# A change to a kernel

A Trainium2 kernel in raw Bass. Each change is traced through the code before it is run; then its result is given, and at the end why.

## The inputs

From the reference program:

~~~python
kernel_name = 'mk_hybrid_d1_jaxref_r8_f1d7cb'
~~~

The reference program's inputs, by name, type and shape:

~~~text
L0_attn_a_hidden_states: float32 [1, 2048, 256]
L0_attn_a_Wq: float32 [256, 384]
L0_attn_a_Wk: float32 [256, 384]
L0_attn_a_Wv: float32 [256, 384]
L0_attn_a_Wa: float32 [256, 6]
L0_attn_a_Wb: float32 [256, 6]
L0_attn_a_Wg: float32 [256, 384]
L0_attn_a_Wo: float32 [384, 256]
L0_attn_a_conv_q: float32 [384, 4]
L0_attn_a_conv_k: float32 [384, 4]
L0_attn_a_conv_v: float32 [384, 4]
L0_attn_a_rms_w: float32 [64]
L0_attn_b_Wq: float32 [256, 256]
L0_attn_b_Wkv: float32 [256, 64]
L0_attn_b_Wk: float32 [64, 256]
L0_attn_b_Wv: float32 [64, 256]
L0_attn_b_Wo: float32 [256, 256]
L0_ffn_gate_up_proj: float32 [8, 352, 256]
L0_ffn_down_proj: float32 [8, 256, 176]
L0_ffn_router_w: float32 [8, 256]
~~~

## The kernel

This version passes the check below. Parts that the changes do not touch are left out, as marked.

~~~python
from contextlib import ExitStack
import numpy as np
import concourse.bass as bass
from concourse import mybir
P = 128
F32 = mybir.dt.float32
F32R = mybir.dt.float32r
BF16 = mybir.dt.bfloat16
I32 = mybir.dt.int32
U32 = mybir.dt.uint32
ALU = mybir.AluOpType
ACT = mybir.ActivationFunctionType
AX = mybir.AxisListType
T, D = 2048, 256
KD = D // P
CH = 512
NCH = T // CH
TPC = CH // P
PAD = 4
EPS = 1e-5
HA, HV, TAPS = 6, 64, 4
# ... lines 22 to 26 left out
HB, HD = 16, 16
LAT = 64
PERSIST = 16
WIN = PERSIST + 2 * P
HG = HB // 2
STK = 3 * HD
# ... lines 33 to 35 left out
def now(it, k=1, n=1):
    return (it + 1) * n + k
def before(it, k=1, n=1):
# ... lines 39 to 65 left out
        def xcols(it, t0=0, n=TPC):
# ... lines 67 to 137 left out
def recurrence(nc, t, x, xn, xTh, xTl, yT, psY, bank, t0, tl, credit, tail_stats_dve, tail_xn_dve, tail_split_dve,
               tail_pool, tail_pe, tail_act, osem, ident, minus_half, m, consts_in, x_chunk):
    ctx = ExitStack()
    with ctx:
# ... lines 142 to 245 left out
        with nc.Block() as block:
            @block.sync
            def _(sp):
                def rows(c):
                    tiles = slice(c * TPC, (c + 1) * TPC)
                    sp.dma_start(x[:].rearrange("p (t d) -> p t d", d=D)[:, tiles],
                                 t["x"].rearrange("(t p) d -> p t d", p=P)[:, tiles]).then_inc(x_chunk[c], 16)
                rows(0)
                sp.dma_start(ident[:], t["ident"]).then_inc(consts_in, 16)
                for dst, src in angle_loads:
                    sp.dma_start(dst, src).then_inc(angle_in, 16)
                rows(1)
                for dst, src in value_loads:
                    sp.dma_start(dst, src).then_inc(value_in, 16)
                for dst, src in gate_loads:
                    sp.dma_start(dst, src).then_inc(gate_in, 16)
                rows(2)
                rows(3)
# ... lines 264 to 509 left out
            def _(dve):
# ... lines 511 to 536 left out
                def fold(u):
                    cols = slice(u * P, (u + 1) * P)
                    dve.wait_ge(folded, 2)
                    for dst, taps_of, src in ((kq, ck_raw, wk_raw), (qq, cq_raw, wq_raw)):
                        for k in range(KD):
                            dve.tensor_tensor(dst[:, k, :, cols], taps_of[:, :, cols],
                                              src[:, k, cols].unsqueeze(1).broadcast_to([P, TAPS, P]), ALU.mult).then_inc(folded, 1)
                    dve.wait_ge(folded, 6 + 5 * u)
                    dve.tensor_tensor(kq[:, :, :, cols], kq[:, :, :, cols], qq[:, :, :, cols], ALU.subtract).then_inc(folded, 1)
                def fold_low(u):
                    cols = slice(u * P, (u + 1) * P)
# ... lines 548 to 566 left out
                def taps(it, j):
                    for i in range(VT):
                        src = vraw[:, i, PAD - TAPS + 1 + j:PAD - TAPS + 1 + j + CH]
                        if j == 0:
                            dve.wait_ge(vg_out, now(it, i + 1, NVG))
                            dve.tensor_scalar(vconv[:, i], src, convv[:, i, 0:1], None, ALU.mult)\
                               .then_inc(tap_done, 1)
                        else:
                            dve.wait_ge(tap_done, now(it, (j - 1) * VT + i + 1, NTAP))
                            dve.scalar_tensor_tensor(vconv[:, i], src, convv[:, i, j:j + 1], vconv[:, i],
# ... lines 577 to 718 left out
        self.both = sb("both", [P, NE, TH], BF16)
# ... lines 720 to 783 left out
def pe_logits(pe, m, xTh, xTl, h, dst):
    for i in range(NTH):
        cols = slice((h * NTH + i) * P, (h * NTH + i + 1) * P)
# ... lines 787 to 797 left out
class Routing:
# ... lines 799 to 804 left out
    def take(self, src):
        dve, m = self.dve, self.m
        parts = src[:, 0:2 * NTH * NE].rearrange("p (t a e) -> p t a e", a=2, e=NE)
# ... lines 808 to 832 left out
    def take_counts(self, src):
        dve, m = self.dve, self.m
        dve.wait_ge(m.pre_ready, 2 * self.turn + self.h + 1)
        self.step(dve.tensor_copy(m.pre[:], src[:, 0:NE * NTH]))
        self.step(dve.tensor_copy(m.tot[:], src[:, NE * NTH:2 * NE * NTH]))
# ... lines 838 to 870 left out
    def shares(self):
        dve, m, h = self.dve, self.m, self.h
        mine = slice(h * NTH, (h + 1) * NTH)
# ... lines 874 to 1187 left out
def host_inputs(a):
# ... lines 1189 to 1200 left out
    for u in range(UNITS):
        for p, h in enumerate(heads_of_tile(u)):
# ... lines 1203 to 1234 left out
def attention(nc, t, routing, x, xn, xTh, xTl, stats, meanvar, vareps, rstd, minus_half, bank, sem, ident):
    NB = T // P
    NHC = NB // 2
    RING = 6
    SLOTS = HB // 2
    NQUAD = SLOTS // 2
    HV1 = HD + 1
    CG = 32
    SCALE = HD ** -0.5
    LEAD = 2
    ctx = ExitStack()
    with ctx:
# ... lines 1247 to 1254 left out
        eye8 = sb("eye8", [P, HB // 2, PERSIST], BF16)
        later = sb("later", [P, P], I32)
        lath, latl = sb("lath", [LAT, 2 * P], F32R), sb("latl", [LAT, 2 * P], F32R)
        qh, ql = sb("qh", [P, KD, 2 * P], F32R), sb("ql", [P, KD, 2 * P], F32R)
        kh, kl = sb("kh", [P, KD, 2 * P], F32R), sb("kl", [P, KD, 2 * P], F32R)
        QS = sb("QS", [P, SLOTS, RING * P], F32R)
        KS = sb("KS", [P, SLOTS, RING * P], F32R)
        KP = sb("KP", [P, SLOTS, 2 * PERSIST], F32R)
        KPT = sb("KPT", [P, SLOTS, P], F32R)
        V = sb("V", [P, RING, HB, HV1])
        VP = sb("VP", [P, NQUAD, 4 * CG])
        OT = sb("OT", [P, NQUAD * P])
        prob = sb("prob", [P, 2, 2, 2 * 2 * P])
        pp = sb("pp", [P, 2 * P])
        m = sb("m", [P, 2, SLOTS])
        mp = sb("mp", [P, 2, SLOTS])
        nm = sb("nm", [P, 2, HB])
        nmT = sb("nmT", [HB, 2, P], F32R)
        rinv = sb("rinv", [P, HB])
        on = sb("on", [P, D])
        oTh, oTl = sb("oTh", [P, KD, P], F32R), sb("oTl", [P, KD, P], F32R)
        flat = prob[:].rearrange("p a b c -> p (a b c)")
        raw = {"bkv": flat[:, 0:128].rearrange("p (k c) -> p k c", k=KD),
               "bq": flat[:, 128:640].rearrange("p (k c) -> p k c", k=KD),
               "bk": flat[0:LAT, 640:896], "bv": flat[0:LAT, 896:1152],
               "bo": flat[:, 1152:1664].rearrange("p (k c) -> p k c", k=KD)}
        psS, psT = bank[0], bank[1]
        psO, psJ = bank[2][:, 0], bank[2][:, 1]
        psY, psX = bank[3][:, 0], bank[3][:, 1]
        own_s = psS[:].rearrange("p h (i w k) -> p h i w k", i=2, w=2)
        own_t = psT[:].rearrange("p h (i w k) -> p h i w k", i=2, w=2)
        o_heads = psX.rearrange("p (h s) -> p h s", s=CG)
        w_in = {n: sem("b_in_" + n) for n in shapes}
        mask_in = sem("b_mask_in")
        wh_done, wl_done = sem("b_wh"), sem("b_wl")
        q_pads, k_pads = sem("b_q_pads"), sem("b_k_pads")
        v_ones, kp_zero, vp_zero = sem("b_v_ones"), sem("b_kp_zero"), sem("b_vp_zero")
        masks_done = sem("b_masks")
        kp_done, vp_in = sem("b_kp"), sem("b_vp_in")
        lat_ready, lath_done, latl_done = sem("b_lat"), sem("b_lath"), sem("b_latl")
        q_ready, qh_done, ql_done = sem("b_q"), sem("b_qh"), sem("b_ql")
        k_ready, kh_done, kl_done = sem("b_k"), sem("b_kh"), sem("b_kl")
        v_ready, v_done = sem("b_v"), sem("b_vdone")
        q_in, k_in = [sem("b_q_in0"), sem("b_q_in1")], [sem("b_k_in0"), sem("b_k_in1")]
        s_ready, sel_done, m_done = sem("b_s"), sem("b_sel"), sem("b_m")
        sp_ready, sp_done, nm_done = sem("b_sp"), sem("b_spdone"), sem("b_nm")
        mt_ready, nmt_done, nm_in = sem("b_mt"), sem("b_nmt"), [sem("b_nm_in0"), sem("b_nm_in1")]
        t_ready, e_done, kept = sem("b_t"), sem("b_e"), sem("b_kept")
        tp_ready, ep_done = sem("b_tp"), sem("b_ep")
        pp_zero, vp_done, pv_done, ot_done, o_ready = sem("b_pp_zero"), sem("b_vp"), sem("b_pv"), sem("b_ot"), sem("b_o")
        ri_done, on_done = sem("b_ri"), sem("b_on")
        oT_ready, oh_done, ol_done = sem("b_oT"), sem("b_oh"), sem("b_ol")
        y_ready, x_new = sem("b_y"), sem("b_x")
        st_done, mv_done = sem("b_st"), sem("b_mv")
        ve_done, rstd_done = sem("b_ve"), sem("b_rstd")
        xn_done, xT_ready, xh_done, xl_done = sem("b_xn"), sem("b_xT"), sem("b_xh"), sem("b_xl")
        def quad(n, u):
            return NQUAD * n + u
        def halves(n):
            return 96 * (n // 2 + 1)
        def ring(n):
            return slice((n % RING) * P, (n % RING + 1) * P)
        def ring2(hc):
            return slice((2 * hc % RING) * P, (2 * hc % RING + 2) * P)
        def xblk(b):
            return x[:, b * D:(b + 1) * D]
        NSTEP = NQUAD + 1
        PERIODS = NB + 4
        PROJ = {}
        for hc in range(1, NHC):
            PROJ[2 * hc - 2, 0] = ("lat", hc)
            PROJ[2 * hc - 2, 2] = ("q", hc)
            PROJ[2 * hc - 2, 4] = ("k", hc)
            PROJ[2 * hc - 1, 2] = ("v", hc)
        with nc.Block() as block:
            @block.sync
            def _(sp):
                for n in shapes:
                    sp.dma_start(raw[n], t[n].rearrange("(k p) m -> p k m", p=P) if n in ("bq", "bkv", "bo") else t[n])\
                      .then_inc(w_in[n], 16)
                sp.dma_start(maskf[:], t["bmask"]).then_inc(mask_in, 16)
# ... lines 1336 to 1343 stand in the diff
                        for blk, src in enumerate((qh, ql, qh)):
                            rows = slice(64 * half + HD * blk, 64 * half + HD * blk + HD)
                            sp.dma_start(QS[rows, :, ring2(hc)].bitcast(F32),
# ... lines 1347 to 1354 stand in the diff
                        for blk, src in enumerate((kh, kh, kl)):
                            rows = slice(64 * half + HD * blk, 64 * half + HD * blk + HD)
                            sp.dma_start(KS[rows, :, ring2(hc)].bitcast(F32),
                                         src[64 * half:64 * half + 64].bitcast(F32)).then_inc(k_in[hc % 2], 16)
                def max_rows(n):
                    sp.wait_ge(nmt_done, n + 1)
                    for half in range(2):
                        row = 64 * half + 3 * HD
# ... lines 1363 to 1375 stand in the diff
                    hc = n // 2 + 1
                    if hc < NHC and n % 2 == 0:
                        stack_q(hc)
# ... lines 1379 to 1387 stand in the diff
                    r = 64 * half
                    pool.tensor_copy(KP[r:r + STK, :, half * PERSIST:(half + 1) * PERSIST],
                                     KS[r:r + STK, :, 0:PERSIST]).then_inc(kp_done, 1)
                    for i in range(NQUAD):
                        c = (2 * i + half) * PERSIST
                        pool.tensor_copy(KPT[r:r + STK + 1].rearrange("p (g i) c -> p g i c", g=2)[:, :, i, c:c + PERSIST],
                                         KS[r:r + STK + 1].rearrange("p (g i) c -> p g i c", g=2)[:, :, i, 0:PERSIST])\
                            .then_inc(kp_done, 1)
                def rstd_of(b):
                    pool.wait_ge(mv_done, b + 1)
                    pool.tensor_scalar(vareps[:, 0:1], meanvar[:, 0, 1:2], EPS, None, ALU.add).then_inc(ve_done, 1)
                    pool.wait_ge(ve_done, b + 1)
                    pool.wait_ge(xn_done, b)
                    pool.tensor_tensor(rstd[:, 0:1], vareps[:, 0:1], minus_half[:, 0:1], ALU.pow).then_inc(rstd_done, 1)
                def keep(b, u):
                    pool.wait_ge(e_done, quad(b, u + 1))
                    halves_of = prob[:, quad(b, u) % 2].rearrange("p h (i w k) -> p (h i) w k", i=2, w=2)
                    if b > 0:
                        pool.affine_select(halves_of[:, :, 0], halves_of[:, :, 0], [[0, 4], [-1, P]], ALU.is_gt, 0.0,
                                           base=0, channel_multiplier=1)
                    pool.affine_select(halves_of[:, :, 1], halves_of[:, :, 1], [[0, 4], [1, P]], ALU.is_ge, 0.0,
                                       base=0, channel_multiplier=-1).then_inc(kept, 1)
                for n in range(PERIODS):
                    b = n - LEAD
                    for u in range(NSTEP):
                        if 0 <= b < NB and u >= 1:
                            keep(b, u - 1)
                        if u == 1 and 0 <= n - 4 < NB:
                            rstd_of(n - 4)
            @block.tensor
            def _(pe):
                def project(dst, name, c0, c1, hc):
                    n = 0
                    for k in range(KD):
                        for w, xx in ((wh, xTh), (wl, xTh), (wh, xTl)):
                            mm = pe.matmul(dst, w[name][:, k, c0:c1], xx[:, k, hc * 2 * P:(hc + 1) * 2 * P],
                                           start=n == 0, stop=n == 3 * KD - 1)
                            n += 1
                    return mm
                def task(what, hc):
                    if what == "lat":
                        if hc == 0:
                            pe.wait_ge(wl_done, 1)
                        else:
                            pe.wait_ge(v_done, hc)
                        if 2 * hc - 2 >= 5:
                            pe.wait_ge(xl_done, 2 * hc - 6)
                        project(psJ[0:LAT, 0:2 * P], "bkv", 0, LAT, hc).then_inc(lat_ready, 1)
                    elif what == "q":
                        if hc == 0:
                            pe.wait_ge(wl_done, 2)
                        pe.wait_ge(latl_done, hc + 1)
                        if hc >= 2:
                            pe.wait_ge(nmt_done, 2 * hc - 2)
                        for g in range(KD):
                            mm = project(psJ[:, g * 2 * P:(g + 1) * 2 * P], "bq", g * P, (g + 1) * P, hc)
                        mm.then_inc(q_ready, 1)
                    elif what == "k":
                        if hc == 0:
                            pe.wait_ge(wl_done, 3)
                        pe.wait_ge(ql_done, hc + 1)
                        if 2 * hc - 2 >= 4:
                            pe.wait_ge(xl_done, 2 * hc - 5)
                        for g in range(KD):
                            for n, (w, z) in enumerate(((wh, lath), (wl, lath), (wh, latl))):
                                mm = pe.matmul(psJ[:, g * 2 * P:(g + 1) * 2 * P], w["bk"][:, g * P:(g + 1) * P], z[:],
                                               start=n == 0, stop=n == 2)
                        mm.then_inc(k_ready, 1)
                    else:
                        if hc == 0:
                            pe.wait_ge(wl_done, 4)
                        pe.wait_ge(kl_done, hc + 1)
                        if hc >= 1:
                            pe.wait_ge(nmt_done, 2 * hc - 1)
                        for j in range(2):
                            for n, (w, z) in enumerate(((wh, lath), (wl, lath), (wh, latl))):
                                mm = pe.matmul(psJ[:, j * D:(j + 1) * D], z[:, j * P:(j + 1) * P], w["bv"][:],
                                               start=n == 0, stop=n == 2)
                        mm.then_inc(v_ready, 1)
                def scores(n, u):
                    if u == 0:
                        if n % 2 == 0:
                            pe.wait_ge(q_in[n // 2 % 2], halves(n // 2))
                            pe.wait_ge(k_in[n // 2 % 2], halves(n // 2))
# ... lines 1472 to 1475 left out
                    if n == 0:
                        for half in range(2):
                            for i in range(2):
                                pe.matmul(own_s[:, half, i, 1], maskT[:, 1], eye[:], start=i == 0, stop=False,
                                          skip_group_check=True)
                    for i in range(2):
                        for half in range(2):
                            rows = slice(64 * half, 64 * half + STK)
                            q = QS[rows, 2 * u + i, ring(n)]
                            if n == 0:
                                mm = pe.matmul(own_s[:, half, i, 1], q, KS[rows, 2 * u + i, ring(n)],
                                               start=False, stop=True, skip_group_check=True)
                            elif n % RING == 0:
                                pe.matmul(own_s[:, half, i, 0], q, KS[rows, 2 * u + i, ring(n - 1)],
                                          start=True, stop=True)
                                mm = pe.matmul(own_s[:, half, i, 1], q, KS[rows, 2 * u + i, ring(n)],
                                               start=True, stop=True)
                            else:
                                both = slice(ring(n - 1).start, ring(n).stop)
                                mm = pe.matmul(psS[:, half, 2 * i * P:2 * (i + 1) * P], q, KS[rows, 2 * u + i, both],
                                               start=True, stop=True)
                    mm.then_inc(s_ready, 1)
                def scores_persist(n):
                    pe.wait_ge(m_done, quad(n, NQUAD))
                    if n == 1:
                        pe.wait_ge(kp_done, 2 * (NQUAD + 1))
                        pe.matmul(psS[:, 0, 0:2 * P], maskT[:, 1],
                                  eye[:, 0:PERSIST].unsqueeze(1).broadcast_to([P, HB, PERSIST]), start=True, stop=True)
                    for s in range(SLOTS):
                        mm = pe.matmul(psS[:, 0, s * 2 * PERSIST:(s + 1) * 2 * PERSIST], QS[:, s, ring(n)],
                                       KP[:, s], start=n > 1, stop=True, skip_group_check=True)
                    mm.then_inc(sp_ready, 1)
                def transposed(b, u):
# ... lines 1509 to 1515 left out
                    for i in range(2):
                        for w in range(2):
                            if b == 0 and w == 0:
                                continue
                            for half in range(2):
                                rows = slice(64 * half, 64 * half + 64)
                                mm = pe.matmul(own_t[:, half, i, w], KS[rows, 2 * u + i, ring(b - 1 + w)],
                                               QS[rows, 2 * u + i, ring(b)], start=True, stop=True)
                    mm.then_inc(t_ready, 1)
                def transposed_persist(b):
# ... lines 1526 to 1531 left out
                    for s in range(SLOTS):
                        g = s // NQUAD
                        mm = pe.matmul(psT[:, 0, g * P:(g + 1) * P], KPT[:, s], QS[:, s, ring(b)],
                                       start=b > 1 and s % NQUAD == 0, stop=s % NQUAD == NQUAD - 1, skip_group_check=True)
                    mm.then_inc(tp_ready, 1)
                def values_persist(b):
                    if b == 0:
                        pe.wait_ge(pp_zero, 1)
                        pe.wait_ge(vp_in, 16 * HB // 2)
# ... lines 1541 to 1543 left out
                    for u in range(NQUAD):
                        g = u // 2
                        mm = pe.matmul(psO[:, u * P:(u + 1) * P], VP[:, u], pp[:, g * P:(g + 1) * P],
                                       start=u == 0, stop=True, skip_group_check=True)
                    mm.then_inc(vp_done, 1)
                def values(b, u):
                    if u == 0 and b % 2 == 0:
                        pe.wait_ge(v_done, b // 2 + 1)
                    pe.wait_ge(kept, quad(b, u + 1))
                    for w in range(2):
                        if b == 0 and w == 0:
                            continue
                        for i in range(2):
                            for half in range(2):
                                j = 2 * i + half
                                c = (2 * i + w) * P
                                mm = pe.matmul(psO[CG * j:CG * j + HV1, u * P:(u + 1) * P], V[:, (b - 1 + w) % RING, 4 * u + j],
                                               prob[:, quad(b, u) % 2, half, c:c + P],
                                               start=False, stop=True, skip_group_check=True)
                    mm.then_inc(pv_done, 1)
                def values_back(b):
# ... lines 1565 to 1567 left out
                    for u in range(NQUAD):
                        mm = pe.transpose(psX[:, u * P:(u + 1) * P], OT[:, u * P:(u + 1) * P], ident[:])
                    mm.then_inc(o_ready, 1)
                def max_transposed(n):
# ... lines 1572 to 1574 left out
                    elif n % 2 == 0 and n // 2 + 1 <= NHC - 1:
                        pe.wait_ge(kl_done, n // 2 + 2)
                    elif n >= 4:
                        pe.wait_ge(xl_done, n - 3)
                    pe.transpose(psJ[0:HB, 0:P], nm[:, n % 2], ident[:]).then_inc(mt_ready, 1)
# ... lines 1580 to 1596 left out
                def tail_transposed(b):
                    pe.wait_ge(xn_done, b + 1)
                    hc = (b + 4) // 2 + 1 if b % 2 == 0 else (b + 5) // 2
                    if hc < NHC:
                        pe.wait_ge(ql_done if b % 2 == 0 else v_done, hc + 1)
# ... lines 1602 to 1609 left out
                for n in range(PERIODS):
                    b = n - LEAD
                    for u in range(NSTEP):
                        if u == 0 and 1 <= b < NB:
                            transposed_persist(b)
                        if n < NB and u < NQUAD:
# ... lines 1616 to 1622 left out
                        if u == 0 and 0 <= b - 1 < NB:
                            values(b - 1, NQUAD - 1)
                            if b >= 2:
                                project_out(b - 2)
                        if u == 0 and b - 1 == NB:
                            project_out(b - 2)
                        if u == 1 and 0 <= n - 3 < NB:
                            values_back(n - 3)
                        if u == 4 and 0 <= n - 4 < NB:
                            tail_transposed(n - 4)
                        if u == 4 and 1 <= n < NB:
                            scores_persist(n)
                        if (n, u) in PROJ:
                            task(*PROJ[n, u])
                        if u == 1 and 0 <= n - 1 < NB:
                            max_transposed(n - 1)
                        if u == 3 and 0 <= n - 3 < NB:
                            out_transposed(n - 3)
            @block.scalar
            def _(act):
                def task(what, hc):
                    if what == "lat":
                        act.wait_ge(lat_ready, hc + 1)
                        if hc > 0:
                            act.wait_ge(v_ready, hc)
                        act.activation(lath[:], psJ[0:LAT, 0:2 * P], ACT.Copy).then_inc(lath_done, 1)
                    elif what == "q":
                        act.wait_ge(q_ready, hc + 1)
                        if hc > 0:
                            act.wait_ge(q_in[(hc - 1) % 2], halves(hc - 1))
                        act.activation(qh[:].rearrange("p k c -> p (k c)"), psJ, ACT.Copy).then_inc(qh_done, 1)
                    elif what == "k":
                        act.wait_ge(k_ready, hc + 1)
                        if hc > 0:
                            act.wait_ge(k_in[(hc - 1) % 2], halves(hc - 1))
                        act.activation(kh[:].rearrange("p k c -> p (k c)"), psJ, ACT.Copy).then_inc(kh_done, 1)
                    else:
                        act.wait_ge(v_ready, hc + 1)
                        if hc == 0:
                            act.wait_ge(v_ones, 1)
                        if hc >= 3:
                            act.wait_ge(pv_done, quad(2 * hc - 4, NQUAD))
                        r = 2 * hc % RING
                        act.activation(V[:, r:r + 2, :, 0:HD],
                                       psJ.rearrange("p (j h d) -> p j h d", j=2, d=HD), ACT.Copy).then_inc(v_done, 1)
                def expo(b, u):
                    act.wait_ge(t_ready, quad(b, u) + 1)
                    if quad(b, u) >= 2:
                        act.wait_ge(pv_done, quad(b, u) - 1)
                    dst = prob[:, quad(b, u) % 2]
                    if b == 0:
                        ins = act.activation(dst.rearrange("p h (i w k) -> p h i w k", i=2, w=2)[:, :, :, 1],
                                             own_t[:, :, :, 1], ACT.Exp, scale=SCALE)
                    else:
                        ins = act.activation(dst, psT[:], ACT.Exp, scale=SCALE)
                    ins.then_inc(e_done, 1)
                def expo_persist(b):
                    act.wait_ge(tp_ready, b)
                    act.wait_ge(vp_done, b)
                    act.activation(pp[:], psT[:, 0, 0:2 * P], ACT.Exp, scale=SCALE).then_inc(ep_done, 1)
                def values_out(b):
                    act.wait_ge(pv_done, quad(b, NQUAD))
                    if b > 0:
                        act.wait_ge(o_ready, b)
                    act.activation(OT[:], psO, ACT.Copy).then_inc(ot_done, 1)
                def max_out(n):
                    act.wait_ge(mt_ready, n + 1)
                    if n >= 2:
                        act.wait_ge(nm_in[n % 2], 32 * (n // 2))
                    act.activation(nmT[:, n % 2], psJ[0:HB, 0:P], ACT.Copy).then_inc(nmt_done, 1)
                def out_high(b):
                    act.wait_ge(oT_ready, b + 1)
                    if b > 0:
                        act.wait_ge(y_ready, b)
                    act.activation(oTh[:].rearrange("p k c -> p (k c)"), psY[:, 0:D], ACT.Copy).then_inc(oh_done, 1)
                def tail_high(b):
                    act.wait_ge(xT_ready, b + 1)
                    act.activation(xTh[:, :, b * P:(b + 1) * P], psJ[:, 0:D].rearrange("p (k c) -> p k c", k=KD), ACT.Copy)\
                       .then_inc(xh_done, 1)
                for i, n in enumerate(shapes):
                    act.wait_ge(w_in[n], 16)
# ... lines 1704 to 1709 stand in the diff
                    for u in range(NSTEP):
                        if 0 <= b < NB:
                            if u > 0:
                                expo(b, u - 1)
                            elif b >= 1:
                                expo_persist(b)
                        if u == 0 and 0 <= b - 1 < NB:
                            values_out(b - 1)
                        if u == 4 and 0 <= n - 4 < NB:
                            tail_high(n - 4)
                        if (n, u) in PROJ:
                            task(*PROJ[n, u])
                        if u == 1 and 0 <= n - 1 < NB:
                            max_out(n - 1)
                        if u == 3 and 0 <= n - 3 < NB:
                            out_high(n - 3)
            @block.vector
            def _(dve):
                def task(what, hc):
                    if what == "lat":
                        dve.wait_ge(lath_done, hc + 1)
                        dve.tensor_tensor(latl[:], psJ[0:LAT, 0:2 * P], lath[:].bitcast(F32), ALU.subtract).then_inc(latl_done, 1)
                    elif what == "q":
                        dve.wait_ge(qh_done, hc + 1)
                        dve.tensor_tensor(ql[:].rearrange("p k c -> p (k c)"), psJ,
                                          qh[:].rearrange("p k c -> p (k c)").bitcast(F32), ALU.subtract).then_inc(ql_done, 1)
                    elif what == "k":
                        dve.wait_ge(kh_done, hc + 1)
                        dve.tensor_tensor(kl[:].rearrange("p k c -> p (k c)"), psJ,
                                          kh[:].rearrange("p k c -> p (k c)").bitcast(F32), ALU.subtract).then_inc(kl_done, 1)
                def maxima(n, u):
                    dve.wait_ge(s_ready, quad(n, u) + 1)
                    if n > 0:
                        dve.copy_predicated(own_s[:, :, :, 1],
                                            later[:].unsqueeze(1).unsqueeze(1).broadcast_to([P, 2, 2, P]),
                                            own_s[:, :, :, 0]).then_inc(sel_done, 1)
                        dve.wait_ge(sel_done, quad(n - 1, u) + 1)
                    dve.tensor_reduce(m[:, :, 2 * u:2 * u + 2], own_s[:, :, :, 1], AX.X, ALU.max).then_inc(m_done, 1)
                def maxima_persist(n):
                    if n >= 2:
                        dve.wait_ge(mt_ready, n - 1)
                    if n == 0:
                        dve.wait_ge(m_done, quad(0, NQUAD))
                        dve.tensor_scalar(nm[:, 0], m[:].rearrange("p h s -> p (h s)"), -1.0, None, ALU.mult).then_inc(nm_done, 1)
                        return
                    dve.wait_ge(sp_ready, n)
                    dve.tensor_reduce(mp[:].rearrange("p h s -> p s h"),
                                      psS[:, 0, 0:2 * P].rearrange("p (s h c) -> p s h c", h=2, c=PERSIST),
                                      AX.X, ALU.max, negate=True).then_inc(sp_done, 1)
                    dve.wait_ge(sp_done, n)
                    dve.scalar_tensor_tensor(nm[:, n % 2], m[:].rearrange("p h s -> p (h s)"), -1.0,
                                             mp[:].rearrange("p h s -> p (h s)"), ALU.mult, ALU.min).then_inc(nm_done, 1)
                def normalize(b):
                    dve.wait_ge(o_ready, b + 1)
                    if b > 0:
                        dve.wait_ge(oT_ready, b)
                    dve.reciprocal(rinv[:], o_heads[:, :, HD]).then_inc(ri_done, 1)
                    dve.wait_ge(ri_done, b + 1)
                    dve.tensor_tensor(on[:].rearrange("p (h d) -> p h d", d=HD), o_heads[:, :, 0:HD],
                                      rinv[:].unsqueeze(2).broadcast_to([P, HB, HD]), ALU.mult).then_inc(on_done, 1)
                def out_low(b):
                    dve.wait_ge(oh_done, b + 1)
                    dve.tensor_tensor(oTl[:].rearrange("p k c -> p (k c)"), psY[:, 0:D],
                                      oTh[:].rearrange("p k c -> p (k c)").bitcast(F32), ALU.subtract).then_inc(ol_done, 1)
                def add_and_stats(b):
                    dve.wait_ge(y_ready, b + 1)
                    dve.tensor_tensor(xblk(b), psY[:, D:2 * D], xblk(b), ALU.add).then_inc(x_new, 1)
                    dve.wait_ge(x_new, b + 1)
                    dve.bn_stats(stats[:, 0, :], xblk(b)).then_inc(st_done, 1)
                    dve.wait_ge(st_done, b + 1)
                    if b > 0:
                        dve.wait_ge(rstd_done, b)
                    dve.bn_aggr(meanvar[:, 0, :], stats[:, 0, :]).then_inc(mv_done, 1)
                def tail_norm(b):
                    dve.wait_ge(rstd_done, b + 1)
                    if b > 0:
                        dve.wait_ge(xT_ready, b)
                    dve.tensor_scalar(xn[:, b, :], xblk(b), meanvar[:, 0, 0:1], rstd[:, 0:1], ALU.subtract, ALU.mult)\
                       .then_inc(xn_done, 1)
                def tail_low(b):
# ... lines 1790 to 1796 stand in the diff
                    if n == "bq":
                        task("lat", 0)
                task("q", 0)
                task("k", 0)
                dve.memset(V[:], 1.0).then_inc(v_ones, 1)
                dve.memset(KP[:].bitcast(F32), 0.0).then_inc(kp_zero, 1)
                dve.memset(KPT[:].bitcast(F32), 0.0).then_inc(kp_zero, 1)
                dve.memset(VP[:], 0.0).then_inc(vp_zero, 1)
                dve.memset(pp[:], 0.0).then_inc(pp_zero, 1)
                dve.wait_ge(mask_in, 32)
                dve.tensor_copy(maskT[:], maskf[:]).then_inc(masks_done, 1)
                dve.tensor_copy(eye[:], ident[:]).then_inc(masks_done, 1)
                dve.tensor_copy(eye8[:], ident[:, 0:PERSIST].unsqueeze(1).broadcast_to([P, HB // 2, PERSIST])).then_inc(masks_done, 1)
                for n in range(PERIODS):
                    b = n - LEAD
                    for u in range(NSTEP):
                        if n < NB and u < NQUAD:
                            maxima(n, u)
                        if (n, u) in PROJ and u == 0:
                            task(*PROJ[n, u])
                        if u == 1 and 0 <= n - 4 < NB:
                            add_and_stats(n - 4)
                        if u == 2:
                            if 0 <= n - 3 < NB:
                                normalize(n - 3)
                            if 0 <= n - 4 < NB:
                                tail_norm(n - 4)
                        if u == 3 and (n, 2) in PROJ:
                            task(*PROJ[n, 2])
                        if u == 4:
                            if 0 <= n - 3 < NB:
                                out_low(n - 3)
                            if 0 <= n - 4 < NB:
                                tail_low(n - 4)
                            if n < NB:
                                maxima_persist(n)
                            if (n, u) in PROJ:
                                task(*PROJ[n, u])
def attention_inputs(a):
    g = lambda n: np.asarray(a["L0_attn_b_" + n])
    r, c = np.arange(P)[:, None], np.arange(P)[None, :]
    mask = np.stack([np.where(r > c, 0.0, MASKED), np.where(r <= c, 0.0, MASKED)], 1)
    order = np.arange(D).reshape(D // 64, 4, HD).transpose(0, 2, 1).reshape(-1)
    heads = [g_ * 8 + half * 4 + j for j in range(4) for g_ in range(2) for half in range(2)]
    byslot = np.concatenate([np.arange(h * HD, (h + 1) * HD) for h in heads])
    return {"bq": g("Wq")[:, order], "bkv": g("Wkv"), "bk": g("Wk")[:, order], "bv": g("Wv")[:, byslot],
            "bo": g("Wo")[byslot],
            "bmask": mask.astype(np.float32), "blater": (c > r).astype(np.int32)}
def kernel(**inputs):
    import concourse.bacc as bacc
    from concourse.bass_utils import run_bass_kernel_spmd
    nc = bacc.Bacc("TRN2", target_bir_lowering=False, num_devices=1)
    arrays = {f"in_{n}": np.ascontiguousarray(v) for n, v in host_inputs(inputs).items()}
    t = {n[3:]: nc.dram_tensor(n, v.shape, mybir.dt.from_np(v.dtype), kind="ExternalInput").ap()
         for n, v in arrays.items()}
    out = nc.dram_tensor("out_dram", (T, D), F32, kind="ExternalOutput").ap()
    build(nc, t, out)
    r = run_bass_kernel_spmd(nc, [arrays], core_ids=[0])
    return r.results[0]["out_dram"].reshape(1, T, D)
~~~

## The check

Each version is built for the chip and then run in the instruction-level simulator with its race detector on. The run must end, and the outputs must be finite and agree with the reference within bounds. A version can fail by a data race, a semaphore race, a deadlock, NaN or inf, wrong values, a read of memory that it has not written, or a refusal by the build. The simulator fills memory that was never written with NaN and refuses most reads of bytes that still belong to an earlier tile.

## Change 1, to the kernel above

~~~diff
--- before.py
+++ after.py
@@ -1336,8 +1336,8 @@
                 sp.dma_start(later[:], t["blater"]).then_inc(mask_in, 16)
                 def stack_q(hc):
                     sp.wait_ge(ql_done, hc + 1)
-                    if hc == 0:
-                        sp.wait_ge(q_pads, 2)
+                    if hc < RING // 2:
+                        sp.wait_ge(q_pads, 2 * (hc + 1))
                     if hc >= 3:
                         sp.wait_ge(t_ready, quad(2 * hc - 5, NQUAD))
                     for half in range(2):
@@ -1347,8 +1347,8 @@
                                          src[64 * half:64 * half + 64].bitcast(F32)).then_inc(q_in[hc % 2], 16)
                 def stack_k(hc):
                     sp.wait_ge(kl_done, hc + 1)
-                    if hc == 0:
-                        sp.wait_ge(k_pads, 2)
+                    if hc < RING // 2:
+                        sp.wait_ge(k_pads, 2 * (hc + 1))
                     if hc >= 3:
                         sp.wait_ge(t_ready, quad(2 * hc - 4, NQUAD))
                     for half in range(2):
@@ -1363,13 +1363,6 @@
                         sp.dma_start(QS[row:row + 1, :, ring(n)].bitcast(F32),
                                      nmT[half * SLOTS:(half + 1) * SLOTS, n % 2].bitcast(F32)).then_inc(nm_in[n % 2], 16)
                 stack_q(0)
-                stack_k(0)
-                sp.wait_ge(v_done, 1)
-                sp.wait_ge(vp_zero, 1)
-                for i in range(HB // 2):
-                    c = i % 4 * CG
-                    sp.dma_start(VP[i * PERSIST:(i + 1) * PERSIST, i // 4:NQUAD:2, c:c + HV1],
-                                 V[0:PERSIST, 0].rearrange("p (g i) d -> p g i d", g=2)[:, :, i]).then_inc(vp_in, 16)
                 for n in range(PERIODS):
                     if 0 <= n - 1 < NB:
                         max_rows(n - 1)
@@ -1379,9 +1372,12 @@
                         stack_k(hc)
             @block.gpsimd
             def _(pool):
-                pool.memset(QS[32:64].bitcast(F32), 0.0).then_inc(q_pads, 1)
-                pool.memset(KS[32:64].bitcast(F32), 1.0).then_inc(k_pads, 1)
-                pool.memset(KS[96:128].bitcast(F32), 1.0).then_inc(k_pads, 1)
+                for hc in range(RING // 2):
+                    for r in (32, 96):
+                        pool.memset(QS[r:r + 32, :, ring2(hc)].bitcast(F32), 0.0).then_inc(q_pads, 1)
+                    for r in (32, 96):
+                        pool.memset(KS[r:r + 32, :, ring2(hc)].bitcast(F32), 1.0).then_inc(k_pads, 1)
+                pool.wait_ge(k_pads, 2 * (RING // 2))
                 pool.wait_ge(k_in[0], 96)
                 pool.wait_ge(kp_zero, 2)
                 for half in range(2):
@@ -1704,6 +1700,19 @@
                     act.activation(wh[n][:], raw[n], ACT.Copy).then_inc(wh_done, 1)
                 for what in ("lat", "q", "k", "v"):
                     task(what, 0)
+                act.wait_ge(kl_done, 1)
+                act.wait_ge(k_pads, 2)
+                for half in range(2):
+                    for blk, src in enumerate((kh, kh, kl)):
+                        rows = slice(64 * half + HD * blk, 64 * half + HD * blk + HD)
+                        act.dma_start(KS[rows, :, ring2(0)].bitcast(F32), src[64 * half:64 * half + 64].bitcast(F32))\
+                           .then_inc(k_in[0], 16)
+                act.wait_ge(v_done, 1)
+                act.wait_ge(vp_zero, 1)
+                for i in range(HB // 2):
+                    c = i % 4 * CG
+                    act.dma_start(VP[i * PERSIST:(i + 1) * PERSIST, i // 4:NQUAD:2, c:c + HV1],
+                                  V[0:PERSIST, 0].rearrange("p (g i) d -> p g i d", g=2)[:, :, i]).then_inc(vp_in, 16)
                 act.wait_ge(wl_done, 5)
                 for n in range(PERIODS):
                     b = n - LEAD
@@ -1790,7 +1799,6 @@
                     dve.wait_ge(xh_done, b + 1)
                     dve.tensor_tensor(xTl[:, :, b * P:(b + 1) * P], psJ[:, 0:D].rearrange("p (k c) -> p k c", k=KD),
                                       xTh[:, :, b * P:(b + 1) * P].bitcast(F32), ALU.subtract).then_inc(xl_done, 1)
-                dve.memset(QS[96:128].bitcast(F32), 0.0).then_inc(q_pads, 1)
                 for i, n in enumerate(shapes):
                     dve.wait_ge(wh_done, i + 1)
                     dve.tensor_tensor(wl[n][:], raw[n], wh[n][:].bitcast(F32), ALU.subtract).then_inc(wl_done, 1)
~~~

### Trace

1. Hunks, in order.
   - `stack_q`: the wait `q_pads, 2` for hc 0 becomes `2 * (hc + 1)` for hc 0 to 2.
   - `stack_k`: the same with `k_pads`.
   - SP prologue: `stack_k(0)`, the waits on `v_done` and `vp_zero`, and the eight VP loads are removed.
   - Pool: three full-ring memsets become twelve, on rows 32:64 and 96:128 of QS (0.0) and KS (1.0), by ring pair. A wait `k_pads >= 6` is added.
   - Activation: six KS stacking DMAs (`k_in[0]`) and eight VP DMAs (`vp_in`) are added after `task("v", 0)`.
   - Vector: the QS[96:128] memset is removed.

2. Pad coverage. `ring2(hc)` gives columns 0:256, 256:512 and 512:768 for hc 0, 1, 2, and RING * P = 768, so the three trips cover the whole ring. Rows 32:64 and 96:128 are written in both tensors. The old code had QS 32:64 on Pool, QS 96:128 on Vector and KS on Pool. The bytes and values are the same, so the removed Vector memset is fully replaced.

3. Operand rules for the memsets. The start partitions are 32 and 96, with 32 partitions each, in SBUF. The pattern is [32, 8, 256] with the partition in dim 0. The `bitcast(F32)` keeps the element size. They are legal for Pool.

4. Pad counts. `q_pads` reads 2 after pair 0, 4 after pair 1 and 6 after pair 2; `k_pads` is alike. Could `q_pads >= 2` be met by the wrong two memsets? Every increment comes from Pool's one stream. The Trainium skill's GPSIMD reference completes an instruction only when all eight cores report done, and each core works through instructions in order. Memset 3 cannot complete before memsets 1 and 2, so a value of 2 means pair 0.

5. Overwriting pads. Stack rows for blk 2 are 32:48 and 96:112, inside the pads. `stack_q(0)` waits for 2. SP's loop at n = 0 runs `stack_q(1)` with 4 and `stack_k(1)` with 4; at n = 2 the counts are 6 and 6. At n = 4, hc = 3 has no pad wait and returns to pair 0; SP has already passed `q_pads >= 6` and `k_pads >= 6`. Each DMA follows its memset.

6. Row 48 and row 112. `max_rows(n)` writes QS at `ring(n)`. `max_rows(0)` and `max_rows(1)` use pair 0, which SP waited for in `stack_q(0)`. `max_rows(2)` runs at n = 3, after `stack_q(1)`; `max_rows(4)` runs at n = 5, after `stack_q(2)`. The zeroing always comes first, so no maximum is erased.

7. Tensor engine reads of pads. `scores_persist(n)` reads all 128 rows of `QS[:, s, ring(n)]`, and `transposed` reads rows 48:64 and 112:128. For blocks 0 and 1, `q_in[0] >= 96` carries SP's `q_pads >= 2`. For blocks 2 and 3, `q_in[1] >= 96` carries 4; for 4 and 5, `q_in[0] >= 192` carries 6. KS pair 0 comes through `k_in[0] >= 96` from Activation, after `act.wait_ge(k_pads, 2)`; later pairs come through SP. The pads are written before use.

8. Moved KS stacking. It reads `kh` and `kl`. `act.wait_ge(kl_done, 1)` covers kl; Vector waited on `kh_done` before writing kl, so kh's write has completed too, without leaning on Activation's issue order. Six DMAs at 16 give 96, as before. The destination `ring2(0)` matches what `stack_k(0)` wrote. A DMA from Activation is a permitted hardware-generated DMA.

9. Reuse of `kh` and `kl`. `task("k", 1)` on Activation has `act.wait_ge(k_in[(hc - 1) % 2], halves(hc - 1))`, which is `k_in[0] >= 96`. Vector's kl write follows `kh_done >= 2`. Both come after the six DMAs land.

10. Two queues now increment `k_in[0]`: Activation first, then SP for hc = 2, 4, 6. Could SP's increments fill the first 96? `stack_k(2)` waits `kl_done >= 3`. That needs the third kh from Activation, which is issued after Activation passed `k_in[0] >= 96` at hc = 1. The first 96 are therefore complete before SP adds any. For the next, `halves(2)` = 192, and `stack_k(4)` follows `task("k", 3)`, which waits for 192. The DMA page's hazard of two transfers in flight filling one count does not arise between groups.

11. VP loads. They read `V[0:PERSIST, 0]`, whose values come under `v_done >= 1` and whose ones column comes from `v_ones`, which `task("v", 0)` awaited. The destination was zeroed by Vector's VP memset, covered by `vp_zero >= 1`. The total is 8 * 16 = 128, equal to `16 * HB // 2` in `values_persist(0)`. Slot 0 of V is rewritten at hc = 3 behind `pv_done >= quad(2, 4)`, that is 12. The Tensor engine reaches that count only after its `vp_in` wait.

12. Pool's KP and KPT copies. KPT reads `KS[r:r + STK + 1]`, so row 48 comes from a pad memset and rows 0:48 from DMAs. `k_pads >= 6` orders the memset across Q7 cores, and `k_in[0] >= 96` orders the DMAs. `kp_zero >= 2` covers the destinations. `stack_k(3)` rewrites those columns after `t_ready >= quad(2, 4)` = 12, which follows the Tensor engine's `kp_done` wait in `scores_persist(1)`.

13. Could the new Activation waits form a cycle? `kl_done` 1 needs Vector's `task("k", 0)`, which needs `kh_done` 1, already issued. `k_pads` 2 needs Pool memsets with no wait before them. `v_done` 1 is Activation's own and already issued. `vp_zero` follows Vector's V, KP and KPT memsets, which have no waits. `wl_done` 5 comes from before those. Pool's own wait for 6 follows its six KS memsets. Then `scores(0, 0)` needs `k_in[0]`, whose DMAs are issued before Activation's loop. No circle appears.

14. Waits removed from SP: `kl_done` 1, `k_pads` 2, `v_done` 1, `vp_zero` 1. What SP issues next is `stack_q(1)`, reading qh and ql under `ql_done >= 2`. It touches neither V nor VP. `stack_k(1)` has `kl_done >= 2` and `k_pads >= 4`. Nothing leaned on the removed waits.

15. WAW of Activation's pair 0 DMAs against SP's `stack_k(3)`: the Tensor engine waited `k_in[0] >= 96` before block 0 and raised `t_ready` to 12 later. Ordered.

16. Weighing. No fault was found. The riskiest new access is the KS stacking on Activation's queue that shares `k_in[0]` with SP; `act.wait_ge(k_in[(hc - 1) % 2], halves(hc - 1))` at hc = 1 closes both the reuse and the semaphore question. The remaining doubt is an unseen rule about one semaphore fed by two DMA queues, on which the Trainium skill does not say anything. The forecast is that the version should pass.

Verdict before the run: it passes the check (chance of passing: 88 in 100).

### Result

The version passed the check. It also gave the right result on a Trainium2 chip.

## Why change 1 passed

A near version failed with a data race:

~~~text
RaceCondition: Serialization hazard (Pool instruction with Q7 core 0 writing SBUF partitions 32-47 then Pool instruction with Q7 core 2 writing SBUF partitions 32-47): the earlier instruction is Pool instruction #133 and engine Pool is only synchronized with Pool instructions through #126 when the current instruction issues; two Q7 cores both reading, or both writing, the same 16 SBUF partitions at the same time can corrupt data and hang the Pool engine (seen on trn2 hardware). Make the Pool engine wait for the earlier instruction's completion before it issues the current one.
Earlier instruction:
[cut]
~~~

From that version to this one:

~~~diff
--- before.py
+++ after.py
@@ -1378,4 +1378,5 @@
                     for r in (32, 96):
                         pool.memset(KS[r:r + 32, :, ring2(hc)].bitcast(F32), 1.0).then_inc(k_pads, 1)
+                pool.wait_ge(k_pads, 2 * (RING // 2))
                 pool.wait_ge(k_in[0], 96)
                 pool.wait_ge(kp_zero, 2)
~~~

The version holds at the step from Pool's pad memsets to its KP and KPT copies. Per the message, no two Q7 cores may both write, or both read, the same 16 SBUF partitions at once, whichever tensor is touched. Cores count from the operand's start partition. `KS[r:r + 32, ...]` with r = 32 puts core 0 on partitions 32-47. `KP[r:r + STK, ...]` with r = 0 covers 48 partitions from 0 and puts core 2 there. The core and partition pair is exactly the message's.

`pool.wait_ge(k_pads, 2 * (RING // 2))`, that is 6, waits for all six KS memsets. Without it, `k_in[0] >= 96` carries only Activation's `act.wait_ge(k_pads, 2)`, the first ring pair. If ids run consecutively, #126 is likely the fourth memset (KS, r = 96, pair 0). Seven later, #133 is likely the eleventh (KS, r = 32, pair 2), and the writer after it the first KP copy.

Before the change, Pool issued only three memsets, both `k_pads` increments came after its QS memset, and `stack_k(0)` waited `k_pads >= 2` before raising `k_in[0]`. That chain covered them all. Splitting by ring pair made the 2 mean one third of the KS work. The completed version also gave the right result on the chip; the near version on a chip is not run.

The trace in hindsight. The forecast was right. Step 12 decided it: "`k_pads >= 6` orders the memset across Q7 cores". It names the right line and role, but not the conflict: core 0 of a memset starting at 32 and core 2 of a copy starting at 0, both on 32-47, even across KS and KP. Step 16 placed the main risk in the shared `k_in[0]` instead. The passing run settles that step's open doubt, two DMA queues feeding one semaphore, for the simulator's checks; the chip run gave correct output. It does not establish a general rule for such sharing.

To carry over. When one Pool memset is split into several, or Pool operands start at different partitions, map each instruction's cores from its own start partition, and where two different Q7 cores would both write, or both read, the same 16 SBUF partitions, check that a wait or an explicit drain before the later instruction covers the last such earlier one, not just the first portion.
